# A change to a kernel

A Trainium2 kernel in raw Bass. Each change is traced through the code before it is run; then its result is given, and at the end why.

## The inputs

From the reference program:

~~~python
kernel_name = 'mk_vit_tower_cls_d1_tok_img256_3e24b0'
~~~

The reference program's inputs, by name, type and shape:

~~~text
x: float32 [32, 256, 64, 64]
cls_tok: float32 [1, 1, 256]
L0_tok_ln_q_w: float32 [256]
L0_tok_ln_q_b: float32 [256]
L0_tok_Wq: float32 [256, 256]
L0_tok_ln_kv_w: float32 [256]
L0_tok_ln_kv_b: float32 [256]
L0_tok_Wkv: float32 [512, 256]
L0_tok_proj_w: float32 [256, 256]
L0_tok_proj_b: float32 [256]
L0_attn_W_ih: float32 [256, 256]
L0_attn_W_hh: float32 [256, 256]
L0_attn_b_ih: float32 [256]
L0_attn_b_hh: float32 [256]
L0_ffn_router_w: float32 [8, 256]
L0_ffn_w1: float32 [8, 256, 256]
L0_ffn_b1: float32 [8, 256]
L0_ffn_w2: float32 [8, 256, 256]
L0_ffn_b2: float32 [8, 256]
~~~

## The kernel

This version passes the check below. Parts that the changes do not touch are left out, as marked.

~~~python
from contextlib import ExitStack
import concourse.bass as bass
from concourse import mybir
P = 128
F32 = mybir.dt.float32
F16 = mybir.dt.float16
ALU = mybir.AluOpType
ACT = mybir.ActivationFunctionType
X = mybir.AxisListType.X
B, C, IMG, STRIDE = 32, 256, 64, 4
HEADS, E = 8, 8
NPIX = STRIDE * STRIDE
D = C // HEADS
CC = C // P
TOKS = (IMG // STRIDE) ** 2
UNITS = B * TOKS // P
HALVES = TOKS // P
GP = P // NPIX
G = P // GP
PIX = P * NPIX
XBUF = 4
TS = 4
SUB = TS * NPIX
SUBS = PIX // SUB
XPARTS = 4
WSC = 64.0
EPS = 1e-5
XC = 3
T_ALL = UNITS + 1
SIZES = [31, 23, 11]
GROUPS = range(len(SIZES))
FIRST = [sum(SIZES[:g]) for g in GROUPS]
WIDE = 2 * P
TILES = [(2 * P * n + E * (WIDE - 1)) // WIDE for n in SIZES]
# ... lines 35 to 41 stand in the diff
    def __init__(self, j, k):
        self.j, self.k = j, k
        self.two = k % 2
    def count(self, per, plus):
        return self.j * (self.width * per) + (self.k * per + plus)
class Unit(Turn):
    width = XBUF
    def __init__(self, j, k):
        super().__init__(j, k)
        self.x = k % XBUF
        self.c = k % XC
    def before(self, n=1):
        return Unit(self.j, self.k - n)
def wait(eng, sem, unit, per, plus):
    v = unit.count(per, plus)
    if isinstance(v, int) and v <= 0:
        return
    eng.wait_ge(sem, v)
def wait_all(eng, waits):
    values = [(sem, unit.count(per, plus)) for sem, unit, per, plus in waits]
    for _, v in values:
        eng.compute_val(v)
    for sem, v in values:
        if not isinstance(v, int) or v > 0:
            eng.wait_ge(sem, v)
def over_slots(eng, slot):
    for k in range(UNITS + 3):
        slot(eng, Unit(0, k), k < UNITS, 0 < k <= UNITS, 1 < k <= UNITS + 1, 2 < k <= UNITS + 2, k > 3)
def group_of(t):
    return [g for g in GROUPS if FIRST[g] <= t][-1]
# ... lines 72 to 78 stand in the diff
def vit_tower(nc, xc_in, xp_in, cls_tok, ln_q_w, ln_q_b, wqT, ln_kv_w, ln_kv_w_col, ln_kv_b, wk, wvT, projT, proj_b,
              wihT, whhT, b_ih, b_hh, routerT, w1, b1, w2, b2, ident_in, spread_in, fold_in, pick_in, own_in, iota_in, tri_in, tile_in, before_in, out):
    base_dram = nc.dram_tensor("base_dram", [T_ALL, P, C], F32, kind="Internal").ap()
    rows_dram = nc.dram_tensor("rows_dram", [T_ALL, P, C], F32, kind="Internal").ap()
    xs_dram = [nc.dram_tensor(f"xs{g}_dram", [TILES[g] * WIDE, C], F32, kind="Internal").ap() for g in GROUPS]
    ys_dram = [nc.dram_tensor(f"ys{g}_dram", [TILES[g] * WIDE, C], F32, kind="Internal").ap() for g in GROUPS]
    ctx = ExitStack()
    with ctx:
        def sb(name, shape, dt=F32):
            return ctx.enter_context(nc.sbuf_tensor(name, shape, dt))
        def sem(name):
            return ctx.enter_context(nc.semaphore(name))
        ident = sb("ident", [P, P])
        cls_row = sb("cls_row", [B, C])
        bih_c = sb("bih_c", [P, CC])
        bhh_c = sb("bhh_c", [P, CC])
        rnn_b = sb("rnn_b", [P, CC])
        held = sb("held", [P, 1])
        half_neg = sb("half_neg", [P, G])
        b1_s = sb("b1_s", [P, E, CC])
        clsH = sb("clsH", [P, CC, B])
        xp_kept = [sb(f"xp{i}", [P, G, C]) for i in range(2)]
        xc_kept = sb("xc0", [P, CC, PIX])
        xt = [xc_kept[:, :, :].rearrange("p c (h i n) -> p c h i n", i=2, n=C)[:, i // 4, i % 4, :, :] for i in range(XT)]
        rw_s = sb("rw_s", [P, CC, E])
        tokT = sb("tokT", [P, CC, P])
        tok = [sb(f"tok{i}", [P, C]) for i in range(2)]
        ers = sb("ers", [P, 1])
        eve = sb("eve", [P, 1])
        emv = sb("emv", [P, 2])
        est = sb("est", [P, 6])
        h2 = [sb(f"h2_{i}", [P, C]) for i in range(2)]
        iota8 = sb("iota8", [P, E])
        tile_no = sb("tile_no", [P, NT])
        before8 = sb("before8", [P, E, E])
# ... lines 114 to 122 left out
        ef = sb("ef", [P, NT])
        ec = sb("ec", [P, NT])
# ... lines 125 to 133 left out
        spread = sa("spread", [P, 56])
        fold = sa("fold", [P, SUB])
        pick = sa("pick", [P, 32])
        own = sa("own", [P, TS])
        ones = sa("ones", [P, HEADS])
        lq_w = sa("lq_w", [P, CC])
        lq_b = sa("lq_b", [P, CC])
        lkv_w = sa("lkv_w", [P, CC])
        lkv_b = sa("lkv_b", [P, CC])
# ... lines 143 to 146 left out
        pj_s = sa("pj_s", [P, CC, C])
        ih_s = sa("ih_s", [P, CC, C])
        hh_s = sa("hh_s", [P, CC, C])
# ... lines 150 to 191 left out
        names = """consts_in mem_set prep_pe prep_act prep_dve cls_pe cls_dve cls_pool w_ready
# ... lines 193 to 208 left out
        raw_q, raw_v, sv, wk32, raw_wk = [stage[:, n * CC:(n + 1) * CC, :] for n in range(5)]
        vb_rep = stage[:, 11, :].rearrange("p (c n) -> p c n", n=P)
        vb_col, wk_sum, wk_mean = stage[:, 12, 0:CC], stage[:, 12, 8:8 + CC], stage[:, 12, 16:16 + CC]
        cst, cmv, cve, crs = [stage[0:B, 13, a:b] for a, b in ((0, 6), (8, 10), (12, 13), (16, 17))]
        cxn = stage[0:B, 14, :]
        lkv_w_row = stage[:, 15, :]
        tri32 = stage[:, 10, 0:P]
        stage_b = xc[1][:, :, :].rearrange("p c (h n) -> p (c h) n", n=C)
        projb_row = stage_b[:, 0, :]
# ... lines 218 to 220 left out
        NCONST = 25
        tokens = ExitStack()
        block = tokens.enter_context(nc.Block())
        def unit_number(eng, u, ahead=0):
            n = u.j * XBUF + (u.k + ahead)
            return n if isinstance(n, int) else eng.snap(n, min_val=0, max_val=UNITS - 1)
# ... lines 227 to 231 left out
            for q in range(XPARTS):
                c, h = q // 2, q % 2 * (PIX // 2)
                sp.dma_start(xc[i][:, c, h:h + PIX // 2], xc_in[n, :, c, h:h + PIX // 2]).then_inc(xc_sem[i], 16)
        def load_xp(sp, i, n):
            for q in range(XPARTS):
                g = slice(q * G // XPARTS, (q + 1) * G // XPARTS)
                sp.dma_start(xp[i][:, g, :], xp_in[n, :, g, :]).then_inc(xp_sem[i], 16)
        def route_stats(dve, t):
            dve.wait_ge(s["h2_done"], t + 1)
            dve.bn_stats(est[:, :], h2[t % 2][:, :]).then_inc(s["e_stat"], 1)
            dve.wait_ge(s["e_stat"], t + 1)
            dve.memset(held[:, :], 0.0)
            dve.bn_aggr(emv[:, :], est[:, :]).then_inc(s["e_var"], 1)
            dve.wait_ge(s["e_var"], t + 1)
            dve.tensor_scalar(eve[:, :], emv[:, 1:2], EPS, None, ALU.add).then_inc(s["e_ve"], 1)
        def route_norm(dve, t):
            dve.wait_ge(s["e_rs"], t + 1)
            if t >= 2:
                dve.wait_ge(s["base_done"], t - 1)
                dve.wait_ge(row_out[t % 2], 16 * (t // 2))
                dve.wait_ge(s["et_ps"], t - 1)
            dve.tensor_scalar(tok[t % 2][:, :], h2[t % 2][:, :], emv[:, 0:1], ers[:, 0:1], ALU.subtract,
                              ALU.mult).then_inc(s["tok_done"], 1)
        def cls_out(dve, bank):
            dve.wait_ge(s["cls_turned"], 1)
            dve.wait_ge(base_out[0], 16 * UNITS // 2)
            dve.tensor_tensor(h2[0][0:B, :], bank[0:B, 0:C], cls_row[:, :], ALU.add).then_inc(s["h2_done"], 1)
        def route_scale(pool, t):
            pool.wait_ge(s["e_ve"], t + 1)
            pool.tensor_tensor(ers[:, :], eve[:, :], half_neg[:, 0:1], ALU.pow).then_inc(s["e_rs"], 1)
        def route_base(pool, t):
            pool.wait_ge(s["tok_done"], t + 1)
            pool.tensor_tensor(h2[t % 2][:, :], h2[t % 2][:, :], tok[t % 2][:, :], ALU.add).then_inc(s["base_done"], 1)
        def turn_tok(pe, t, bank):
            pe.wait_ge(s["tok_done"], t + 1)
            if t == UNITS - 1:
                pe.wait_ge(s["h2_done"], T_ALL)
            if t >= UNITS - 1:
                pe.wait_ge(s["lg_done"], t)
            if t + 4 < UNITS:
                pe.wait_ge(s["qT_done"], 2 * (t + 5))
            for c in range(CC):
                last = pe.transpose(bank[:, c * P:(c + 1) * P], tok[t % 2][:, c * P:(c + 1) * P], ident[:, :])
            last.then_inc(s["et_ps"], 1)
        def logits(pe, t, bank):
            pe.wait_ge(s["tokT_done"], t + 1)
            for c in range(CC):
                last = pe.matmul(bank[:, 256:256 + E], tokT[:, c, :], rw_s[:, c, :], start=(c == 0), stop=(c == CC - 1))
            last.then_inc(s["lg_ps"], 1)
        def turn_cls(pe, bank):
            pe.wait_ge(s["clsH_done"], B)
            pe.wait_ge(s["h2_done"], UNITS)
            for c in range(CC):
                last = pe.transpose(bank[0:B, c * P:(c + 1) * P], clsH[:, c, :], ident[:, :])
            last.then_inc(s["cls_turned"], 1)
        def route_turned(act, t, bank):
            act.wait_ge(s["et_ps"], t + 1)
            act.wait_ge(s["lg_ps"], t)
            act.activation(tokT[:, :, :].rearrange("p c t -> p (c t)"), bank[:, 0:C], ACT.Copy).then_inc(s["tokT_done"], 1)
        def route_logits(act, t, bank):
            act.wait_ge(s["lg_ps"], t + 1)
            act.activation(lg_all[:, t, :], bank[:, 256:256 + E], ACT.Copy).then_inc(s["lg_done"], 1)
        def keep_base(sp, t):
            sp.wait_ge(s["base_done"], t + 1)
            sp.dma_start(base_dram[t], h2[t % 2][:, :]).then_inc(base_out[t % 2], 16)
        def keep_row(sp, t):
            sp.wait_ge(s["tok_done"], t + 1)
            sp.dma_start(rows_dram[t], tok[t % 2][:, :]).then_inc(row_out[t % 2], 16)
        x_in = xp_sem + xc_sem + [sem(f"x{i}_in") for i in range(XT - XBUF - XC)]
        x_before = [XPARTS * 16 * len(range(i, UNITS, XBUF)) for i in range(XBUF)]
        x_before += [XPARTS * 16 * len(range(i, UNITS, XC)) for i in range(XC)] + [0] * (XT - XBUF - XC)
        def load_tile(sp, g, j, k):
            src = xs_dram[g][j * WIDE:(j + 1) * WIDE, :].rearrange("(p i) c -> p i c", i=2)
            sp.dma_start(xt[k % XT], src).then_inc(x_in[k % XT], 16)
        def row_ready(eng, t):
# ... lines 307 to 314 left out
        def scatter(pool, t, xrow=xrow, xrow_in=xrow_in, sent=sent, first=0):
            g = group_of(t)
            i, q = (t - first) % len(xrow), (t - first) // len(xrow)
            n = B if t == UNITS else P
# ... lines 319 to 350 left out
        def route_piece(dve, g, part):
# ... lines 352 to 354 left out
            io = iota8[:, :].unsqueeze(1).to_broadcast([P, n, E])
# ... lines 356 to 392 left out
                step(dve.tensor_tensor(gate[1][:, a:b], T["m2"], T["mrec"], ALU.mult))
            if part == 5:
                dve.wait_ge(s["rk_done"], g + 1)
                step(dve.tensor_scalar(cnt["ke"][:, :], ranks_s[:, n * E:(n + 1) * E], 1.0 / WIDE, 0.5 - 0.5 / WIDE,
                                       ALU.mult, ALU.add))
                step(dve.tensor_scalar(cnt["kr"][:, :], cnt["ke"][:, :], ROUND, None, ALU.add))
                step(dve.tensor_scalar(cnt["kf"][:, :], cnt["kr"][:, :], -ROUND, None, ALU.add))
                step(dve.tensor_tensor(offm[:, :, :], cnt["kf"][:, :].unsqueeze(1).to_broadcast([P, E, E]), before8[:, :, :], ALU.mult))
                step(dve.tensor_reduce(cnt["off"][:, :], offm[:, :, :], X, ALU.add))
                step(dve.tensor_scalar(cnt["offw"][:, :], cnt["off"][:, :], float(WIDE), None, ALU.mult))
            if part == 6:
                step(dve.tensor_tensor(S["rk"], ranks_s[:, 0:n * E].rearrange("p (t e) -> p t e", e=E),
                                       cnt["offw"][:, :].unsqueeze(1).to_broadcast([P, n, E]), ALU.add))
                for k in range(2):
                    step(dve.tensor_tensor(S["cand"], S[f"oh{k + 1}"], S["rk"], ALU.mult))
                    step(dve.tensor_reduce(T[f"s{k + 1}"], S["cand"], X, ALU.add))
                step(dve.tensor_copy(slot_u[0][:, a:b], T["s1"]))
                dve.tensor_copy(slot_u[1][:, a:b], T["s2"]).then_inc(s["slots_done"], 1)
            assert done[0] == ROUTE * g + PARTS[part + 1], (part, done[0] - ROUTE * g)
            if part == 7:
                experts_of(dve, g)
        PARTS = [0, 2, 8, 14, 19, 21, 27, 33, 33]
        ROUTE = PARTS[-1]
        def experts_of(dve, g):
            n = TILES[g]
            ge = chain_s[:, 0:3, :].rearrange("p a n -> p (a n)")[:, 0:n * E].rearrange("p (t e) -> p t e", e=E)
            dve.tensor_tensor(cnt["upto"][:, :], cnt["off"][:, :], cnt["kf"][:, :], ALU.add).then_inc(s["tab"], 1)
            dve.wait_ge(s["tab"], 4 * g + 1)
            dve.tensor_tensor(ge, tile_no[:, 0:n].unsqueeze(2).to_broadcast([P, n, E]),
                              cnt["upto"][:, :].unsqueeze(1).to_broadcast([P, n, E]), ALU.is_ge).then_inc(s["tab"], 1)
            dve.wait_ge(s["tab"], 4 * g + 2)
            dve.tensor_reduce(ef[:, 0:n], ge, X, ALU.add).then_inc(s["tab"], 1)
            dve.wait_ge(s["tab"], 4 * g + 3)
# ... lines 426 to 452 stand in the diff
            load_xc(sp, 0, 0)
            load_xp(sp, 1, 1)
            sp.wait_ge(s["w_ready"], 2)
            load_xc(sp, 1, 1)
            load_xp(sp, 2, 2)
            load_xc(sp, 2, 2)
            load_xp(sp, 3, 3)
            pieces = [(g, q, min(q + 3, 2 * TILES[g])) for g in GROUPS for q in range(0, 2 * TILES[g], 3)]
            sp.wait_ge(s["zero_set"], 1)
            ours = [n for n, (g, q, e) in enumerate(pieces) if g == 0]
            clear_at = [2 + n * 3 // 2 for n in ours]
            def clear_rows(sp, n):
                g, q, e = pieces[n]
                sp.dma_start(xs_dram[g][q * P:e * P, :].rearrange("(k p) r -> p k r", p=P),
                             zero[:, :].unsqueeze(1).to_broadcast([P, e - q, C])).then_inc(clear[g], 16)
            def slot(sp, u, front, mid, back, end, late):
                v, t = u.before(), u.k - 4
                if u.k in clear_at:
                    clear_rows(sp, clear_at.index(u.k))
                for q in scatter_now(u.k):
                    load_row(sp, q)
                if mid and v.k + XC < UNITS:
                    wait(sp, s["s_ps"], v, 1, 1)
                    load_xc(sp, v.c, v.k + XC)
                if u.k == UNITS - 1:
                    sp.wait_ge(s["s_ps"], UNITS - 2)
                    for e in range(E):
                        sp.dma_start(w1_in_s[:, e, :, :], w1[e].rearrange("(c p) n -> p c n", p=P)).then_inc(w1_in, 16)
                if u.k == UNITS:
                    sp.wait_ge(s["s_ps"], UNITS - 1)
                    for e in range(E):
                        sp.dma_start(w2_in_s[:, e, :, :], w2[e].rearrange("(c p) n -> p c n", p=P)).then_inc(w2_in, 16)
                if mid and v.k + XBUF < UNITS:
                    wait(sp, s["z_ps"], v, 2, 2)
                    load_xp(sp, v.x, v.k + XBUF)
                if UNITS - 3 <= u.k <= UNITS + 1:
# ... lines 489 to 491 left out
                if u.k == UNITS + 2:
                    sp.wait_ge(s["s_ps"], UNITS)
                    for q in range(RX):
                        sp.wait_ge(sent[q], 32 * len(range(q, SIZES[0], RX)))
                    for k in range(AHEAD):
# ... lines 497 to 502 left out
        def _(pool):
# ... lines 504 to 513 left out
            pool.tensor_tensor(crs, cve, half_neg[0:B, 0:1], ALU.pow).then_inc(s["cls_pool"], 1)
# ... lines 515 to 523 left out
            def pixel_scale(pool, u):
                wait(pool, s["px_ve_done"], u, 1, 1)
                wait(pool, s["own_done"], u, 1, 0)
                wait(pool, s["wide_done"], u, 1, 0)
                pool.tensor_tensor(rs_px[:, :], px_ve[:, :], half_neg[:, :], ALU.pow).then_inc(s["px_done"], 1)
                wait(pool, s["px_done"], u, 1, 1)
                wait(pool, s["rep_ps"], u, 1, 0)
                pool.tensor_tensor(rs_wide[:, :, :], rs_px[:, :].unsqueeze(2).to_broadcast([P, G, HEADS]),
                                   ones[:, :].unsqueeze(1).to_broadcast([P, G, HEADS]), ALU.mult).then_inc(s["wide_done"], 1)
                wait(pool, s["pd_done"], u, 1, -1)
                pool.tensor_tensor(rs_own[u.two][:, :, :], rs_px[:, :].unsqueeze(2).to_broadcast([P, G, TS]),
                                   own[:, :].unsqueeze(1).to_broadcast([P, G, TS]), ALU.mult).then_inc(s["own_done"], 1)
            def token_scale(pool, w):
                wait(pool, s["h_ve_done"], w, 1, 1)
                pool.tensor_tensor(h_rs[:, :], h_ve[:, :], half_neg[:, 0:1], ALU.pow).then_inc(s["h_rs_done"], 1)
            def keep_cls(pool, z):
                wait(pool, s["hT_done"], z, 2, 2)
                b = z.j * HALVES + z.k // HALVES
                pool.tensor_copy(clsH[:, :, bass.ds(b, 1)], hT[0][:, :, P:P + 1]).then_inc(s["clsH_done"], 1)
            def slot(pool, u, front, mid, back, end, late):
                w, z = u.before(2), u.before(3)
                if front:
                    mean_scale(pool, u)
                    mean_base(pool, u)
                if late:
                    route_scale(pool, u.k - 4)
                if front:
                    pixel_scale(pool, u)
                if back:
                    token_scale(pool, w)
                if end and z.two == 0:
                    keep_cls(pool, z)
                if late:
                    route_base(pool, u.k - 4)
                for t in scatter_now(u.k):
                    scatter(pool, t)
# ... lines 560 to 565 stand in the diff
                act.activation(rnn_b[:, m:m + 1], bih_c[:, m:m + 1], ACT.Identity, bias=bhh_c[:, m:m + 1]).then_inc(s["prep_act"], 1)
            act.wait_ge(s["prep_pe"], 2)
            act.activation(vb_col, FB[:, 0:CC], ACT.Copy).then_inc(s["prep_act"], 1)
            act.activation(qb_col[:, :], FB[:, 8:8 + CC], ACT.Copy).then_inc(s["prep_act"], 1)
            act.wait_ge(s["cls_pe"], 1)
            act.activation(xnT[:, :, P:P + 1], SB[:, 0:CC * B].rearrange("p (c b) -> p c b", b=B)[:, :, 0:1],
                           ACT.Copy).then_inc(s["w_ready"], 1)
            def mean_out(act, u):
                wait(act, s["rT_ps"], u, 1, 1)
                wait(act, s["rc_done"], u, 1, 0)
                wait(act, s["rn_done"], u, 1, 0)
                act.activation(rT[:, :], FB[:, 0:C], ACT.Copy).then_inc(s["rT_done"], 1)
            def rn_out(act, u):
                wait(act, s["rn_ps"], u, 1, 1)
                act.activation(rnT[:, :, :].rearrange("p c t -> p (c t)"), FB[:, 0:C], ACT.Copy).then_inc(s["rnT_done"], 1)
            def q_out(act, u):
                wait(act, s["q_ps"], u, 1, 1)
                for m in range(CC):
                    act.activation(qT[:, m, :], FB[:, m * P:(m + 1) * P], ACT.Identity, bias=qb_col[:, m:m + 1]).then_inc(s["qT_done"], 1)
            def u_out(act, u):
                wait(act, s["u_ps"], u, 1, 1)
                wait(act, s["s_ps"], u, 1, -1)
                uv = u_s[u.two][:, :, :, :, :].rearrange("p c g (m k) t -> p k m (c g) t", k=4)
                for k in range(4):
                    act.activation(uv[:, k, :, :, :], BIG[k][:, :].rearrange("p (m a t) -> p m a t", m=CC, t=TS),
                                   ACT.Copy).then_inc(s["u_done"], 1)
            def rep_out(act, u):
                wait(act, s["rep_ps"], u, 1, 1)
                wait(act, s["sc_done"], u, 1, 0)
                act.activation(rs_rep[:, :], SB[:, 0:P], ACT.Copy).then_inc(s["rep_done"], 1)
            def exps(act, v):
                wait(act, s["c_sub"], v, 1, 1)
                act.activation(ex[:, :, :], sc[:, :, :], ACT.Exp).then_inc(s["ex_done"], 1)
# ... lines 599 to 625 left out
                                   bias=rnn_b[:, m:m + 1]).then_inc(s["hT_done"], 1)
            def weights_high(act, k):
                if k == 0:
                    act.wait_ge(s["z_ps"], 2 * (UNITS - 3))
                    act.wait_ge(w1_in, 16 * E)
                if k == 2:
                    act.wait_ge(s["z_ps"], 2 * (UNITS - 2))
                    act.wait_ge(w2_in, 16 * E)
                src, dst = (w1_in_s, w1h) if k < 2 else (w2_in_s, w2h)
                for e in range(k % 2 * 4, k % 2 * 4 + 4):
                    act.activation(dst[:, e, :, :], src[:, e, :, :], ACT.Copy, scale=WSC).then_inc(s["w_hi"], 1)
            def slot(act, u, front, mid, back, end, late):
                v, w, z = u.before(), u.before(2), u.before(3)
                if front:
                    mean_out(act, u)
                if back:
                    zT_out(act, w, 0)
                if back:
                    zT_out(act, w, 1)
                if front:
                    rn_out(act, u)
                if back:
                    zT_out(act, w, 2)
                    zT_out(act, w, 3)
                if mid:
                    exps(act, v)
                if front:
                    q_out(act, u)
                if end:
                    xn_out(act, z)
                if back:
                    a_out(act, w)
                if front:
# ... lines 659 to 664 stand in the diff
                    route_logits(act, u.k - 4, FB)
                if mid:
                    z_out(act, v, [0, 1])
                for g, part in pieces_now(u.k):
                    if part == 0:
                        route_exp(act, g)
                    if part == 4:
                        ranks_out(act, g, FB)
                if front:
# ... lines 674 to 681 stand in the diff
            mm = pe.matmul
            pe.wait_ge(s["consts_in"], 16 * (NCONST + 1))
            pe.wait_ge(s["mem_set"], 6)
            for m in range(CC):
                for c in range(CC):
                    last = mm(FB[:, m:m + 1], raw_v[:, c, m * P:(m + 1) * P], lkv_b[:, c:c + 1],
                              start=(c == 0), stop=(c == CC - 1))
            last.then_inc(s["prep_pe"], 1)
            for m in range(CC):
                for c in range(CC):
                    last = mm(FB[:, 8 + m:9 + m], raw_q[:, c, m * P:(m + 1) * P], lq_b[:, c:c + 1],
                              start=(c == 0), stop=(c == CC - 1))
            last.then_inc(s["prep_pe"], 1)
            pe.wait_ge(s["prep_dve"], 4)
            for c in range(CC):
                last = mm(AB[:, 0:C], avg, sv[:, c, :], start=(c == 0), stop=(c == CC - 1))
            last.then_inc(s["prep_pe"], 1)
            pe.wait_ge(s["prep_dve"], 6)
            for c in range(CC):
                last = mm(RB[:, 0:C], vb_rep[:, c, :], pj_s[:, c, :], start=(c == 0), stop=(c == CC - 1))
            last.then_inc(s["prep_pe"], 1)
            pe.wait_ge(s["cls_dve"], 4)
            for c in range(CC):
                last = pe.transpose(SB[:, c * B:(c + 1) * B], cxn[:, c * P:(c + 1) * P], ident[0:B, 0:B])
            last.then_inc(s["cls_pe"], 1)
            pe.wait_ge(s["w_ready"], 2)
            pe.wait_ge(s["tri_done"], 1)
            pe.wait_ge(s["ones_set"], 1)
            def means(pe, u):
                wait_xp(pe, u)
                wait(pe, s["qT_done"], u, 2, 0)
                wait(pe, s["lg_done"], u, 1, -4)
                ranked = sum(FIRST[g] + SIZES[g] + 4 + 4 < u.k for g in GROUPS[:-1])
                if ranked:
                    pe.wait_ge(s["rk_done"], ranked)
                for q in range(4):
                    for k in range(4):
                        last = mm(FB[32 * k:32 * k + 32, 0:C], spread[:, 24 - 8 * q:56 - 8 * q], xp[u.x][:, 4 * k + q, :],
                                  start=(q == 0), stop=(q == 3))
                last.then_inc(s["rT_ps"], 1)
            def turn_rn(pe, u):
                wait(pe, s["rn_done"], u, 1, 1)
                for c in range(CC):
                    last = pe.transpose(FB[:, c * P:(c + 1) * P], rn[:, c * P:(c + 1) * P], ident[:, :])
# ... lines 726 to 743 left out
            def turn_rs(pe, u):
                wait(pe, s["wide_done"], u, 1, 1)
                wait(pe, s["pd_done"], u, 1, 0)
                pe.transpose(SB[:, 0:P], rs_wide[:, :, :].rearrange("p g h -> p (g h)"), ident[:, :]).then_inc(s["rep_ps"], 1)
# ... lines 748 to 762 left out
            def fold_patches(pe, v):
                wait(pe, s["s_masked"], v, 1, 1)
                for n in range(4):
                    last = mm(SB[32 * n:32 * n + 32, 0:P], pick[:, :], sm[:, 2 * n:2 * n + 2, :].rearrange("p r n -> p (r n)"),
                              start=True, stop=True)
                last.then_inc(s["c_ps"], 1)
            def turn_p(pe, v):
                wait(pe, s["p_done"], v, 1, 1)
                pe.transpose(SB[:, 0:P], pr[:, :, :].rearrange("p t n -> p (t n)"), ident[:, :]).then_inc(s["pt_ps"], 1)
            def weigh(pe, v, front, half):
                if half == 0:
                    wait(pe, s["pd_done"], v, 1, 1)
                    if front:
# ... lines 776 to 786 left out
            def turn_z(pe, w, f):
                r, c = f // 2, f % 2
                wait(pe, s["z_done"], w, 4, 3 + r)
                for n in range(4):
                    last = pe.transpose(BIG[f][:, n * P:(n + 1) * P], z_s[:, r, n, c * P:(c + 1) * P], ident[:, :])
# ... lines 792 to 802 left out
            def project_out(pe, w):
                wait(pe, s["aT_done"], w, 1, 1)
                for c in range(CC):
                    last = mm(AB[:, 0:C], aT[:, c, :], pj_s[:, c, :], start=(c == 0), stop=(c == CC - 1))
                last.then_inc(s["pj_ps"], 1)
            def turn_xn(pe, z):
                wait(pe, s["xn_done"], z, 1, 1)
                wait(pe, s["h2_done"], z, 1, 0)
                for c in range(CC):
                    last = pe.transpose(RB[:, c * P:(c + 1) * P], xn[:, c * P:(c + 1) * P], ident[:, :])
                last.then_inc(s["nt_ps"], 1)
            def recur(pe, z, m):
# ... lines 815 to 818 left out
                for c in range(CC):
                    mm(o, hh_s[:, c, m * P:(m + 1) * P], hT[z.two][:, c, 0:n], start=(c == 0), stop=False)
                for c in range(CC):
                    last = mm(o, ih_s[:, c, m * P:(m + 1) * P], xnT[:, c, 0:n], start=False, stop=(c == CC - 1))
                if m == CC - 1:
                    last.then_inc(s["h_ps"], 1)
            def turn_h(pe, z):
                wait(pe, s["hT_done"], z, 2, 2)
                for c in range(CC):
                    last = pe.transpose(RB[:, c * P:(c + 1) * P], hT[z.two][:, c, 0:P], ident[:, :])
                last.then_inc(s["ht_ps"], 1)
            def slot(pe, u, front, mid, back, end, late):
                v, w, z = u.before(), u.before(2), u.before(3)
                if front:
                    means(pe, u)
                if mid:
# ... lines 835 to 838 left out
                if mid:
# ... lines 840 to 842 left out
                if front:
# ... lines 844 to 846 left out
                if mid:
# ... lines 848 to 850 left out
                if front:
# ... lines 852 to 854 left out
                if front:
                    project(pe, u, back)
                if mid:
# ... lines 858 to 873 left out
                if mid:
                    weigh(pe, v, front, 0)
                    weigh(pe, v, front, 1)
                if front:
# ... lines 878 to 880 left out
        def _(dve):
# ... lines 882 to 886 left out
            dve.wait_ge(s["consts_in"], 16 * (NCONST + 1))
            for c in range(CC):
                chain(dve.tensor_scalar(wq_s[:, c, :], raw_q[:, c, :], lq_w[:, c:c + 1], None, ALU.mult))
                chain(dve.tensor_scalar(sv[:, c, :], raw_v[:, c, :], lkv_w[:, c:c + 1], None, ALU.mult))
            dve.bn_stats(cst, cls_row[:, :]).then_inc(s["cls_dve"], 1)
# ... lines 892 to 896 left out
            dve.tensor_scalar(cxn, cls_row[:, :], cmv[:, 0:1], crs, ALU.subtract, ALU.mult).then_inc(s["cls_dve"], 1)
            dve.wait_ge(s["prep_act"], 4)
            for c in range(CC):
                chain(dve.tensor_scalar(vb_rep[:, c, :], ident[:, :], 0.0, vb_col[:, c:c + 1], ALU.mult, ALU.add))
            chain(dve.tensor_tensor(wk32, raw_wk, lkv_w_row.unsqueeze(1).to_broadcast([P, CC, C]), ALU.mult))
# ... lines 902 to 907 left out
            dve.tensor_copy(tri16[:, :], tri32).then_inc(s["tri_done"], 1)
            dve.tensor_tensor(cvec[:, :], RB[:, 0:C], projb_row, ALU.add).then_inc(s["w_ready"], 1)
# ... lines 910 to 932 left out
            def unmask(dve, v):
                wait(dve, s["s_ps"], v, 1, 1)
                dve.tensor_tensor(sm[:, :, :], SB[:, :].rearrange("p (a n) -> p a n", n=SUB),
                                  fold[:, :].unsqueeze(1).to_broadcast([P, SUBS // 4, SUB]), ALU.mult).then_inc(s["s_masked"], 1)
# ... lines 937 to 969 left out
                wait(dve, s["xn_done"], w, 1, 0)
                dve.memset(held[:, :], 0.0)
                dve.bn_aggr(hmv[:, :], hst[:, :]).then_inc(s["h_var"], 1)
                wait(dve, s["h_var"], w, 1, 1)
                dve.tensor_scalar(h_ve[:, :], hmv[:, 1:2], EPS, None, ALU.add).then_inc(s["h_ve_done"], 1)
            def token_norm(dve, z):
                wait(dve, s["h_rs_done"], z, 1, 1)
                wait(dve, s["nt_ps"], z, 1, 0)
                dve.tensor_scalar(xn[:, :], h_s[z.two][:, :], hmv[:, 0:1], h_rs[:, 0:1], ALU.subtract,
                                  ALU.mult).then_inc(s["xn_done"], 1)
            def token_out(dve, z):
                wait(dve, s["ht_ps"], z, 1, 1)
                if z.k >= 2:
                    dve.wait_ge(base_out[z.two], 16 * (z.k // 2))
                dve.tensor_tensor(h2[z.two][:, :], RB[:, 0:C], h_s[z.two][:, :], ALU.add).then_inc(s["h2_done"], 1)
            def weights_low(dve, k):
                src, hi, lo = (w1_in_s, w1h, w1l) if k < 2 else (w2_in_s, w2h, w2l)
                for e in range(k % 2 * 4, k % 2 * 4 + 4):
                    dve.wait_ge(s["w_hi"], 4 * k + e % 4 + 1)
                    dve.scalar_tensor_tensor(lo[:, e, :, :], src[:, e, :, :], WSC, hi[:, e, :, :], ALU.mult,
                                             ALU.subtract).then_inc(s["w_lo"], 1)
            def slot(dve, u, front, mid, back, end, late):
                v, w, z = u.before(), u.before(2), u.before(3)
                if front:
                    stats(dve, u, [0, 1, 2])
                    mean_stats(dve, u)
                    stats(dve, u, [3, 4])
                    mean_norm(dve, u)
                if late:
                    route_stats(dve, u.k - 4)
                if mid:
                    unmask(dve, v)
                if end:
# ... lines 1003 to 1008 stand in the diff
                    logits_in(dve, v)
                if front:
                    stats(dve, u, [6])
                if mid:
                    total(dve, v)
                    divide(dve, v)
                if front:
                    stats(dve, u, [7])
                    pixel_var(dve, u)
                if mid:
                    spread_p(dve, v)
                if back:
                    token_stats(dve, w)
                if end:
# ... lines 1023 to 1030 stand in the diff
        N = TILES_ALL
        BEFORE = [sum(TILES[:g]) for g in GROUPS]
        RF, RX2, YS = 8, 4, 5
        xrow2 = [sb(f"xrow2_{i}", [P, C]) for i in range(RX2)]
        b2_rep = sb("b2_rep", [P, E, C])
        xT = [sb(f"xT{i}", [P, 2, CC, WIDE], F16) for i in range(3)]
        g32 = [sb(f"g32_{i}", [P, CC, WIDE]) for i in range(2)]
        gh = [sb(f"gh{i}", [P, CC, WIDE], F16) for i in range(3)]
        gl = [sb(f"gl{i}", [P, CC, WIDE], F16) for i in range(2)]
        y_s = [sb(f"y_s{i}", [P, 2, C]) for i in range(YS)]
        y1 = [sb(f"y1_{i}", [P, C]) for i in range(RF)]
        y2 = [sb(f"y2_{i}", [P, C]) for i in range(RF)]
        hb = [sb(f"hb{i}", [P, C]) for i in range(RF)]
        mid = [sb(f"mid{i}", [P, C]) for i in range(2)]
        fin = [sb(f"fin{i}", [P, C]) for i in range(RF)]
        TT, L1, Y, RK = pbank[0:2], pbank[2:5], pbank[5:7], pbank[7]
        names = "tt_ps xl_done xT_done l1_ps g_done gl_done y_ps y_done f_mid f_done".split()
        s.update({n: sem("e_" + n) for n in names})
        b2_in = sem("e_b2_in")
        xrow2_in = [sem(f"e_xrow{i}_in") for i in range(RX2)]
        sent2 = [sem(f"e_xrow{i}_sent") for i in range(RX2)]
        y_out = [sem(f"e_y{i}_out") for i in range(YS)]
        ga_in = sent + [sem(f"e_ga{i}_in") for i in range(RF - RX)]
        ga_before = [32 * len(range(q, SIZES[0], RX)) for q in range(RX)] + [0] * (RF - RX)
        hb_in = [sem(f"e_hb{i}_in") for i in range(RF)]
        out_done = clear + xrow_in + [w1_in, w2_in, s["consts_in"]]
        out_before = [16 * ((2 * TILES[g] + 2) // 3) for g in GROUPS]
        out_before += [16 * len(range(q, SIZES[0], RX)) for q in range(RX)] + [16 * E, 16 * E, 16 * (NCONST + 1)]
        def tile_of(k):
            g = [g for g in GROUPS if BEFORE[g] <= k][-1]
            return g, k - BEFORE[g]
        def rows_of(t):
            return B if t == UNITS else P
        ready, final_step = [0.0], {}
# ... lines 1065 to 1077 left out
        def _(sp):
            def load_x(sp, k):
# ... lines 1080 to 1083 left out
                if k >= XT:
                    sp.wait_ge(s["tt_ps"], k - XT + 1)
                load_tile(sp, g, j, k)
            def store_y(sp, k):
                g, j = tile_of(k)
                sp.wait_ge(s["y_done"], k + 1)
                dst = ys_dram[g][j * WIDE:(j + 1) * WIDE, :].rearrange("(p i) c -> p i c", i=2)
                sp.dma_start(dst, y_s[k % YS][:, :, :]).then_inc(y_out[k % YS], 16)
# ... lines 1092 to 1096 left out
            def store_out(sp, t):
                sp.wait_ge(s["f_done"], t + 1)
                dst = out[:, 0, :] if t == UNITS else out[t // HALVES, 1 + t % HALVES * P:1 + (t % HALVES + 1) * P, :]
                sp.dma_start(dst, fin[t % RF][0:rows_of(t), :]).then_inc(out_done[t % RF], 16)
            sp.dma_start(b2_rep[:, :, :], b2.partition_broadcast(P)).then_inc(b2_in, 16)
            for k in range(N + 1):
                if k + AHEAD < N:
                    load_x(sp, k + AHEAD)
                if 0 <= k - 1 < N:
                    store_y(sp, k - 1)
                if k in (3, 5):
                    keep_row(sp, UNITS - 1 + (k - 3) // 2)
                    keep_base(sp, UNITS - 1 + (k - 3) // 2)
# ... lines 1110 to 1124 left out
        def _(pool):
# ... lines 1126 to 1136 left out
            for t in (UNITS - 1, UNITS):
# ... lines 1138 to 1149 left out
        def _(act):
# ... lines 1151 to 1156 left out
            def gelus(act, k):
# ... lines 1158 to 1166 left out
                for m in range(CC):
                    for dst in (g32[k % 2], gh[k % 3]):
                        act.activation(dst[:, m, :], L1[k % 3][:, m * WIDE:(m + 1) * WIDE], ACT.Gelu,
                                       bias=b1_s[:, bass.ds(e, 1), m:m + 1].rearrange("p e n -> p (e n)"),
                                       scale=1.0 / WSC).then_inc(s["g_done"], 1)
            for k in range(-4, N):
# ... lines 1173 to 1176 left out
                if k in (2, 4):
                    route_turned(act, UNITS - 2 + k // 2, RK)
                if k in (3, 5):
                    route_logits(act, UNITS - 2 + k // 2, RK)
# ... lines 1181 to 1185 left out
        def _(pe):
            mm = pe.matmul
            def turn_x(pe, k):
                pe.wait_ge(x_in[k % XT], x_before[k % XT] + 16 * (k // XT + 1))
                if k >= 2:
                    pe.wait_ge(s["xl_done"], k - 1)
                for q in range(CC):
                    for i in range(2):
                        last = pe.transpose(TT[k % 2][:, (2 * q + i) * P:(2 * q + i + 1) * P],
                                            xt[k % XT][:, i, q * P:(q + 1) * P], ident[:, :])
# ... lines 1196 to 1231 left out
            for k in range(-4, N):
# ... lines 1233 to 1238 left out
                if k in (2, 4):
                    turn_tok(pe, UNITS - 2 + k // 2, RK)
                if k in (3, 5):
                    logits(pe, UNITS - 2 + k // 2, RK)
# ... lines 1243 to 1249 left out
        def _(dve):
# ... lines 1251 to 1271 left out
            def final(dve, t):
# ... lines 1273 to 1275 left out
                dve.scalar_tensor_tensor(mid[t % 2][0:n, :], y1[q][0:n, :], gate[0][0:n, t:t + 1], hb[q][0:n, :], ALU.mult,
# ... lines 1277 to 1280 left out
                dve.scalar_tensor_tensor(fin[q][0:n, :], y2[q][0:n, :], gate[1][0:n, t:t + 1], mid[t % 2][0:n, :], ALU.mult,
                                         ALU.add).then_inc(s["f_done"], 1)
            for k in range(-4, N + 1):
# ... lines 1284 to 1289 left out
                if k in (0, 2):
                    route_stats(dve, UNITS - 1 + k // 2)
                if k in (1, 3):
                    route_norm(dve, UNITS - 1 + k // 2)
# ... lines 1294 to 1302 left out
def kernel(x, cls_tok, L0_tok_ln_q_w, L0_tok_ln_q_b, L0_tok_Wq, L0_tok_ln_kv_w, L0_tok_ln_kv_b, L0_tok_Wkv,
# ... lines 1304 to 1310 left out
    xg = np.asarray(x).reshape(B, C // P, P, h, STRIDE, h, STRIDE).transpose(0, 3, 2, 1, 5, 4, 6)
    xg = xg.reshape(B, HALVES, h // HALVES, P, C // P, h, NPIX).transpose(0, 1, 3, 4, 2, 5, 6).reshape(UNITS, P, C // P, PIX)
    xpix = xg.reshape(UNITS, P, C // P, G, P).transpose(0, 4, 3, 2, 1).reshape(UNITS, P, G, C)
# ... lines 1314 to 1316 left out
    arrays = {
        "xg": xg, "xpix": xpix, "cls_tok": np.asarray(cls_tok).reshape(C),
        "ln_q_w": col(L0_tok_ln_q_w), "ln_q_b": col(L0_tok_ln_q_b), "wqT": np.asarray(L0_tok_Wq).T,
        "ln_kv_w": L0_tok_ln_kv_w, "ln_kv_w_col": col(L0_tok_ln_kv_w), "ln_kv_b": col(L0_tok_ln_kv_b),
        "wk": np.asarray(L0_tok_Wkv)[:C], "wvT": np.asarray(L0_tok_Wkv)[C:].T,
        "projT": np.asarray(L0_tok_proj_w).T, "proj_b": L0_tok_proj_b,
        "wihT": np.asarray(L0_attn_W_ih).T, "whhT": np.asarray(L0_attn_W_hh).T,
        "b_ih": col(L0_attn_b_ih), "b_hh": col(L0_attn_b_hh),
        "routerT": np.asarray(L0_ffn_router_w).T, "w1": L0_ffn_w1,
        "b1": np.asarray(L0_ffn_b1).reshape(E * (C // P), P).T, "w2": L0_ffn_w2, "b2": L0_ffn_b2,
        "ident_in": np.eye(P, dtype=np.float32),
        "spread_in": (pix[:, None] // NPIX + 24 == np.arange(56)[None, :]).astype(np.float32) / NPIX,
        "fold_in": (pix[:, None] % TS == np.arange(SUB)[None, :] // NPIX).astype(np.float32),
        "pick_in": (pix[:, None] // TS == np.arange(32)[None, :]).astype(np.float32),
        "own_in": (pix[:, None] // NPIX % TS == np.arange(TS)[None, :]).astype(np.float32),
        "iota_in": np.tile(np.arange(E, dtype=np.float32) - E, (P, 1)),
        "tri_in": (pix[:, None] < pix[None, :]).astype(np.float32),
        "tile_in": np.tile(np.arange(P, dtype=np.float32), (P, 1)),
        "before_in": np.tile((np.arange(E)[None, :] < np.arange(E)[:, None]).astype(np.float32).reshape(-1), (P, 1)),
# ... lines 1336 to 1339 left out
    out = nc.dram_tensor("tower_out", (B, TOKS + 1, C), mb.dt.from_np(np.dtype("float32")), kind="ExternalOutput").ap()
# ... lines 1341 to 1343 left out
~~~

## The check

Each version is built for the chip and then run in the instruction-level simulator with its race detector on. The run must end, and the outputs must be finite and agree with the reference within bounds. A version can fail by a data race, a semaphore race, a deadlock, NaN or inf, wrong values, a read of memory that it has not written, or a refusal by the build. The simulator fills memory that was never written with NaN and refuses most reads of bytes that still belong to an earlier tile.

## Change 1, to the kernel above

~~~diff
--- before.py
+++ after.py
@@ -35,7 +35,7 @@
 TILES_ALL = sum(TILES)
 NT, NMAX = max(TILES), max(SIZES)
 RX = 2
-XT, AHEAD = 8, 5
+XT, AHEAD = 8, 7
 ROUND = 12582912.0
 class Turn:
     width = 1
@@ -72,7 +72,7 @@
 def pieces_now(k):
     return [(g, k - FIRST[g] - SIZES[g] - 4) for g in GROUPS[:-1] if 0 <= k - FIRST[g] - SIZES[g] - 4 < 8]
 def weights_now(k):
-    return {UNITS - 1: [0], UNITS: [1], UNITS + 1: [2, 3]}.get(k, [])
+    return {UNITS - 1: [0], UNITS: [1], UNITS + 2: [2, 3]}.get(k, [])
 def scatter_now(k):
     first = FIRST[0] + SIZES[0] + 4 + 8
     return [t for t in (2 * (k - first), 2 * (k - first) + 1) if 0 <= t < SIZES[0]]
@@ -426,27 +426,27 @@
             dve.tensor_scalar(ec[:, 0:n], ef[:, 0:n], E - 1.0, None, ALU.min).then_inc(s["tab"], 1)
             dve.wait_ge(s["tab"], 4 * g + 4)
             dve.tensor_copy(etab[g][:, :], ec[:, 0:n]).then_inc(s["etab_done"], 1)
+        row_of = lambda a, n: a.partition_broadcast(n)
+        loads = [(ident[:, :], ident_in), (spread[:, :], spread_in), (fold[:, :], fold_in),
+                 (pick[:, :], pick_in), (own[:, :], own_in),
+                 (lq_w[:, :], ln_q_w), (lq_b[:, :], ln_q_b),
+                 (lkv_w[:, :], ln_kv_w_col), (lkv_b[:, :], ln_kv_b),
+                 (bih_c[:, :], b_ih), (bhh_c[:, :], b_hh),
+                 (projb_row, row_of(proj_b, P)), (lkv_w_row, row_of(ln_kv_w, P)),
+                 (cls_row[:, :], row_of(cls_tok, B)),
+                 (raw_q, wqT.rearrange("(c p) n -> p c n", p=P)),
+                 (raw_v, wvT.rearrange("(c p) n -> p c n", p=P)),
+                 (raw_wk, wk.rearrange("(m p) n -> p m n", p=P)),
+                 (pj_s[:, :, :], projT.rearrange("(c p) n -> p c n", p=P)),
+                 (ih_s[:, :, :], wihT.rearrange("(c p) n -> p c n", p=P)),
+                 (hh_s[:, :, :], whhT.rearrange("(c p) n -> p c n", p=P)),
+                 (rw_s[:, :, :], routerT.rearrange("(c p) e -> p c e", p=P)),
+                 (iota8[:, :], iota_in), (tri32, tri_in), (tile_no[:, :], tile_in[:, 0:NT]),
+                 (before8[:, :, :], before_in.rearrange("p (a b) -> p a b", b=E))]
+        assert len(loads) == NCONST
         @block.sync
         def _(sp):
-            row_of = lambda a, n: a.partition_broadcast(n)
-            loads = [(ident[:, :], ident_in), (spread[:, :], spread_in), (fold[:, :], fold_in),
-                     (pick[:, :], pick_in), (own[:, :], own_in),
-                     (lq_w[:, :], ln_q_w), (lq_b[:, :], ln_q_b),
-                     (lkv_w[:, :], ln_kv_w_col), (lkv_b[:, :], ln_kv_b),
-                     (bih_c[:, :], b_ih), (bhh_c[:, :], b_hh),
-                     (projb_row, row_of(proj_b, P)), (lkv_w_row, row_of(ln_kv_w, P)),
-                     (cls_row[:, :], row_of(cls_tok, B)),
-                     (raw_q, wqT.rearrange("(c p) n -> p c n", p=P)),
-                     (raw_v, wvT.rearrange("(c p) n -> p c n", p=P)),
-                     (raw_wk, wk.rearrange("(m p) n -> p m n", p=P)),
-                     (pj_s[:, :, :], projT.rearrange("(c p) n -> p c n", p=P)),
-                     (ih_s[:, :, :], wihT.rearrange("(c p) n -> p c n", p=P)),
-                     (hh_s[:, :, :], whhT.rearrange("(c p) n -> p c n", p=P)),
-                     (rw_s[:, :, :], routerT.rearrange("(c p) e -> p c e", p=P)),
-                     (iota8[:, :], iota_in), (tri32, tri_in), (tile_no[:, :], tile_in[:, 0:NT]),
-                     (before8[:, :, :], before_in.rearrange("p (a b) -> p a b", b=E))]
-            assert len(loads) == NCONST
-            for dst, src in loads:
+            for dst, src in loads[0::2]:
                 sp.dma_start(dst, src).then_inc(s["consts_in"], 16)
             sp.dma_start(b1_s[:, :, :], b1.rearrange("p (e c) -> p e c", e=E)).then_inc(s["consts_in"], 16)
             load_xp(sp, 0, 0)
@@ -560,6 +560,8 @@
             over_slots(pool, slot)
         @block.scalar
         def _(act):
+            for dst, src in loads[1::2]:
+                act.dma_start(dst, src).then_inc(s["consts_in"], 16)
             act.wait_ge(s["consts_in"], 16 * (NCONST + 1))
             act.wait_ge(s["mem_set"], 6)
             for m in range(CC):
@@ -659,6 +661,9 @@
                     u_out(act, u)
                 if late:
                     route_turned(act, u.k - 4, FB)
+                if not (front or mid):
+                    for k in weights_now(u.k):
+                        weights_high(act, k)
                 if end:
                     hidden(act, z)
                 if late:
@@ -674,8 +679,9 @@
                     rep_out(act, u)
                 if mid:
                     z_out(act, v, [2, 3])
-                for k in weights_now(u.k):
-                    weights_high(act, k)
+                if front or mid:
+                    for k in weights_now(u.k):
+                        weights_high(act, k)
             over_slots(act, slot)
         @block.tensor
         def _(pe):
@@ -1003,6 +1009,9 @@
                     token_norm(dve, z)
                 if late:
                     route_norm(dve, u.k - 4)
+                if not (front or mid):
+                    for k in weights_now(u.k):
+                        weights_low(dve, k)
                 if front:
                     stats(dve, u, [5])
                 if mid:
@@ -1023,8 +1032,9 @@
                     token_out(dve, z)
                 for g, part in pieces_now(u.k):
                     route_piece(dve, g, part)
-                for k in weights_now(u.k):
-                    weights_low(dve, k)
+                if front or mid:
+                    for k in weights_now(u.k):
+                        weights_low(dve, k)
             over_slots(dve, slot)
         tokens.close()
         stage_a.close()
~~~

### Trace

1. The hunks in order.
 - `AHEAD = 7`: the prefetch depth of expert tiles; slots `xt[0..7]` in `xc0`, semaphores `x_in`, `tt_ps`.
 - `weights_now`: pieces 2 and 3 move from slot 65 to slot 66 (UNITS is 64).
 - `row_of`, `loads` and the assert move out of the sync function; the sync queue issues `loads[0::2]`. Semaphore `consts_in`.
 - Scalar queue: issues `loads[1::2]` first.
 - ACT slot: `weights_high` goes before `hidden` when neither front nor mid, and stays at the tail otherwise. Semaphores `w_hi`, `w2_in`, `z_ps`.
 - DVE slot: `weights_low` goes after `route_norm` under the same condition. Semaphores `w_hi`, `w_lo`.

2. Slot geometry for AHEAD. PIX is 2048 and CC is 2, so `xc0` holds 4096 floats per partition. The rearrange gives h = 4, i = 2, n = 256, so slot i is `[:, i // 4, i % 4]`: eight disjoint slots of 512 floats. The first-block prefetch now writes slots 0 to 6, where it wrote 0 to 4. Slots 5 and 6 lie in the c = 1 half. Could unit 63 (63 % 3 = 0, so `xc[0]`, taking it as the kept buffer) still be read there? The prefetch sits behind `sp.wait_ge(s["s_ps"], UNITS)`, which covers the score products of unit 63 over both halves. That closes it.

3. Semaphores of the new early slots. `x_in` is xp_sem 0..3, xc_sem 0..2 and one new one, 8 in all. Tile 5 increments xc_sem[1], tile 6 xc_sem[2]. `x_before` adds 64 * 21 = 1344 for each, since `range(1, 64, 3)` and `range(2, 64, 3)` both have 21 members. Question: can a first-block wait on these be met by the tile's increment? Their last users are units 61 and 62, whose loads must have been awaited before their scores; `s_ps >= 64` is later than both. The tile increments come after that wait, so they cannot fill an older count. `turn_x` then waits for 1344 + 16.

4. Reuse of slots in the second block. At loop step k the sync queue loads tile k + 7.
 - k = 0: tile 7, slot 7, not used by an earlier tile, below XT, no wait.
 - k = 1: tile 8, slot 0, waits `tt_ps >= 1`: tile 0 has been transposed.
 - k = 40: tile 47, slot 7, waits `tt_ps >= 40`: tile 39, the previous tenant, is done.
 - TILES are 38, 30 and 18, so N = 86; the last load is tile 85 at k = 78, which waits `tt_ps >= 78`, for tile 77 in slot 5.
 Each wait is exact, and one semaphore never has two tiles in flight, since tile K is issued only after tile K - 8 was awaited and transposed. This heeds the Trainium skill's warning, on its DMA page, that two DMAs in flight on one semaphore spoil its count.

5. Does the tighter wait stop the sync queue? At step k it waits `tt_ps >= k`, then `store_y(sp, k - 1)` waits `y_done >= k`. Tile k - 1 cannot have a y before its own transpose, so the new wait is implied by the next one on the queue. The transposes of tiles up to k - 1 use loads issued by step k - 8 or in the prefetch, so no load behind the wait is needed. At k = 3, the load of tile 10 waits for three transposes before `keep_row(63)`; those transposes do not need that row.

6. Group boundaries. Tile 38 is now requested at k = 31 instead of 33, tile 68 at k = 61 instead of 63. The load's wait for scattered rows is in lines 1080 to 1083, and the row loads for these groups may be in lines 1110 to 1124; both are left out. A row load scheduled on the sync queue in step 31 or 32 would close a cycle. Group 1 has 23 rows and its routing pieces run at slots 58 to 65, before the second block, so 31 steps leave room. Group 2 has 11 rows with 61 steps. Nothing printed shows a cycle; this stays a remainder of doubt.

7. Constants. `loads` has 25 entries: indices 0, 2, .. 24 are 13 transfers on sync, 1, 3, .. 23 are 12 on scalar. With `b1_s` that is 26, and 26 * 16 is what `16 * (NCONST + 1)` demands. The total is only reached when every increment has arrived, so the mixing of two queues cannot meet the printed waits early. ACT issues its twelve before its own wait on that count, and those transfers wait for nothing, so no self-block. A DMA from ACT is hardware-generated, plain, float32 to float32: the Trainium skill allows that from SP and ACT. `out_before` for `consts_in` is also 16 * 26, unchanged.

8. Names and destinations of `loads`. `raw_q`, `tri32`, `projb_row`, `lkv_w_row`, `cls_row` and the `sa` tensors are created above the new place, as is `NCONST`. Could the odd half overtake a sync-queue order that mattered? The sync queue issues `load_xc(sp, 1, 1)` and `load_xc(sp, 2, 2)` only after `w_ready` reaches 2. The DVE increment of `w_ready` follows its wait for all 26 constants, including `projb_row` in `xc[1]`, which ACT now loads. The first `load_xc(sp, 0, 0)` targets a different buffer from `stage_b`, and queue order was never completion order for it.

9. Slot flags at 66. `over_slots` runs k = 0 to 66. At k = 66: front is 66 < 64, false; mid is 66 <= 64, false; back is 66 <= 65, false; end and late are true. The new branch takes pieces 2 and 3. At 63 front is true and at 64 mid is true, so pieces 0 and 1 run at the tail as before. At 65 the list is empty. Both engines use the same condition, so each piece runs once: `w_hi` reaches 16 and `w_lo` 16.

10. Cycle test at slot 66. ACT order: `xn_out(63)`, `route_turned(62)`, `weights_high(2)`, `weights_high(3)`, `hidden(63)`. `route_turned(62)` needs `et_ps >= 63`, from `turn_tok(62)`, which needs `tok_done >= 63`. DVE gives that in `route_norm(62)`, which stands before its `weights_low`. `turn_tok(62)` takes neither the t = 63 waits nor the `qT_done` one. `weights_high(2)` needs `z_ps >= 124` and `w2_in >= 128`. Those come from units up to 61 and from the sync transfers issued at slot 64. ACT then passes without any DVE result later than `route_norm`. DVE's waits are 4 * 2 + 1 = 9 through 16, met in order. `token_out(63)` follows on DVE and needs `ht_ps`, which needs `hidden`, which ACT reaches after the weights. No loop.

11. Memory around the later weights. `w2_in_s` must survive from slot 64 to 66. Its alias is declared in left-out lines; the wait `s_ps >= 63` fits `xc[2]`, freed by unit 62. The only transfers printed for slot 66 are the tile loads, all inside `xc0`, so they do not touch it if that holds. Writes to `w2h` and `w2l` now come later than before, so their wait on `z_ps` covers at least as much. `weights_low` reads `hi` only after ACT's increment.

12. Neighbours of the moved instructions. On DVE, `route_norm` writes `tok[0]`; the first `scalar_tensor_tensor` reads the weights behind its `w_hi` wait, and then `token_out` reads RB and `h_s`. None depends on a neighbour's unfinished result. On ACT the weights touch no PSUM and stand between a read of FB and `hidden`, which waits for its own matmuls.

13. Forecast. The riskiest new access is the early write of tiles 5 and 6 into `xc0`, closed by `sp.wait_ge(s["s_ps"], UNITS)` and, for the counts, by `x_before`. The one open point is the earlier group boundary in step 6, where a hang is possible but not indicated. The version is expected to pass.

Verdict before the run: it passes the check (chance of passing: 87 in 100).

### Result

The version failed with a data race.

~~~text
PsumBankConflict: PSUM bank conflict (core 0): PE WRITE(bank0) and the earlier Activation READ(bank0) both use PSUM bank 0, partitions 0-31, and nothing orders them: the earlier instruction is Activation instruction #1558 and engine PE is only synchronized with Activation instructions through #1557.
Prior Instruction I-5970 : ACT Activation wait:S[lg_ps]>=62 out=[dt.float32@lg_all_set+488:[[520, 128], [1, 8]]] in=[dt.float32@bank0_set+256:[[512, 128], [1, 8]], 0, 1, 0] func=ActivationFunctionType.Copy  update:S[lg_done]++1
Current Instruction I-20144 :  PE Matmult wait:S[tok_done]>=63 out=[dt.float32@bank0_set:[[512, 128], [1, 128]]] in=[dt.float32@ident_set:[[128, 128], [1, 128]], dt.float32@tok0_set:[[256, 128], [1, 128]]] start_tensor_calc=True stop_tensor_calc=True is_transpose=True tile_size=(128, 128) tile_position=(0, 0) 
~~~

## Trying a fix

The earlier instruction, `route_logits(61)`, waits `lg_ps >= 62` and reads columns 256 to 263 of bank 0. The current one, `turn_tok(62)`, waits `tok_done >= 63` and writes that bank. PE is synchronized with ACT only through #1557, one short. `means` normally waits `lg_done`, but runs only with `front`; `turn_tok` waits it only from t = 63. In slot 65, `weights_high` followed `route_logits(61)`, `weights_low` waited on `w_hi`, and slot 66's `route_norm(62)` carried that order through `tok_done`. Moving pieces 2 and 3 to `UNITS + 2`, behind `route_norm`, cut it. A repair can make PE wait `lg_done >= 62`. Widening `turn_tok`'s guard does so and keeps the move. For t = 61, slot 64's `z_out` after `route_logits(60)` likely orders PE through `turn_z`.

~~~diff
--- before.py
+++ after.py
@@ -267,5 +267,5 @@
             if t == UNITS - 1:
                 pe.wait_ge(s["h2_done"], T_ALL)
-            if t >= UNITS - 1:
+            if t >= UNITS - 2:
                 pe.wait_ge(s["lg_done"], t)
             if t + 4 < UNITS:
~~~

At t = 62 PE now waits `lg_done >= 62`, the increment of the very read in the message. That read needs only `logits(61)`, issued by PE in slot 65, so no cycle arises, and later `lg_done` increments follow in ACT order. Another ordering carried by the old place of the weights, or a hang at the group boundaries under `AHEAD = 7`, may still have been hidden, since left-out lines decide both. A pass is the likelier outcome. Chance of passing: 80 in 100.

The patched version passed the check.

The pass confirms that the missing `lg_done` wait for t = 62 was the fault; the patched version was not run on a chip. It is a cure and keeps every part of the change. For t = 61 the try guessed at the left-out body of `z_out` and at the left-out place of `turn_z` before `turn_tok` on PE. Printed lines show another link: piece 1 in slot 64, through `w_hi` and `route_norm(61)`. Where PE issues `logits(61)` is left out too. Should piece 0 or 1 move later, t = 60 or 61 may want that wait too, unless a link in left-out lines already orders PE.

## Why change 1 failed

The deciding rule, in the Trainium skill's PSUM page, goes by bank and 32-partition quadrant, so the disjoint columns of the read and the write do not help. Before the change a handshake meant for the weights protected them by accident. A chip run in which the two overlap can raise `PSUM_COLLISION` and give the read wrong data; not run.

The trace in hindsight. Step 10 held the fact and used it only for a cycle: "`turn_tok(62)` takes neither the t = 63 waits nor the `qT_done` one." It never asked what then ordered PE's write to FB after ACT's read of FB for t = 61. Step 12 looked at neighbours and found that "the weights touch no PSUM". That is true but beside the point, since the moved block carried a handshake: `dve.wait_ge(s["w_hi"], 4 * k + e % 4 + 1)`.

The printed code showed the loss. Evaluating the three conditions of `turn_tok` for t = 60 to 62, and walking `tok_done` back to the last ACT result behind it, would have found the race.

The counts in steps 3, 4, 7 and 9 recount correctly. Step 13 named the AHEAD writes as the riskiest access; the riskiest was the bank 0 write in slot 66, so the group boundary was not "the one open point" either. The hang that steps 6 and 13 left open did not occur in the patched version, which keeps `AHEAD` at 7.

To carry over. When a block with a cross-engine wait is moved later on a queue, list the memory accesses, those of PSUM banks included, that the wait ordered for the instructions now ahead of it, and check that another wait or chain of waits still orders each, above all in the last trips where a guard such as `t + 4 < UNITS` stops holding.
